# A change to a kernel

A Trainium2 kernel in Tile for eight cores. Each change is traced through the code before it is run; then its result is given, and at the end why.

## The inputs

From the reference program:

~~~python
kernel_name = 'mk_decoder_preln_d1_seqx_r4_b667c4'
~~~

The reference program's inputs, by name, type and shape, before any split over the cores:

~~~text
x: bfloat16 [4, 512, 256]
ctx_1024: bfloat16 [4, 1601, 256]
L0_attn_Wz_f: bfloat16 [256, 256]
L0_attn_bz_f: bfloat16 [256]
L0_attn_Wh_f: bfloat16 [256, 256]
L0_attn_bh_f: bfloat16 [256]
L0_attn_Wz_b: bfloat16 [256, 256]
L0_attn_bz_b: bfloat16 [256]
L0_attn_Wh_b: bfloat16 [256, 256]
L0_attn_bh_b: bfloat16 [256]
L0_attn_W_out: bfloat16 [512, 256]
L0_attn_b_out: bfloat16 [256]
L0_xattn_Wq: bfloat16 [256, 256]
L0_xattn_Wk: bfloat16 [256, 256]
L0_xattn_Wv: bfloat16 [256, 256]
L0_ffn_Wq: bfloat16 [256, 512]
L0_ffn_bq: bfloat16 [512]
L0_ffn_bn_gamma: bfloat16 [64]
L0_ffn_bn_beta: bfloat16 [64]
L0_ffn_sub_key0: bfloat16 [32, 32]
L0_ffn_sub_key1: bfloat16 [32, 32]
L0_ffn_expert_down: bfloat16 [256, 256]
L0_ffn_expert_up: bfloat16 [256, 256]
~~~

## The kernel

This version passes the check below.

~~~python
import contextlib
import ml_dtypes
import numpy as np
import concourse.bass as bass
import concourse.tile as tile
from concourse import mybir
from concourse.kernels.custom_comms.operand import DstId, remote_transfer
from concourse.libnrt import (
    TRN2_NUM_CORES_PER_NODE,
    PhysicalAddress,
    get_dma_mask_from_physical,
    logical_to_physical_core_id,
)
F32 = mybir.dt.float32
BF = mybir.dt.bfloat16
AF = mybir.ActivationFunctionType
ALU = mybir.AluOpType
AX = mybir.AxisListType
NT = 1601
NB = 13
REM = NT - 12 * 128
LN2 = float(np.log(2.0))
GROUP = [list(range(8))]
def input_shard_spec():
    return {
        "x": (("core_a", "core_b"), None, None),
        "ctx_1024": (("core_a", "core_b"), None, None),
        "L0_attn_Wz_f": (None, "hbm"),
        "L0_attn_Wh_f": (None, "hbm"),
        "L0_attn_Wz_b": (None, "hbm"),
        "L0_attn_Wh_b": (None, "hbm"),
        "L0_attn_bz_f": ("hbm",),
        "L0_attn_bh_f": ("hbm",),
        "L0_attn_bz_b": ("hbm",),
        "L0_attn_bh_b": ("hbm",),
    }
def _consts():
    eye = np.eye(128, dtype=np.float32)
    bones = np.zeros((128, 4), np.float32)
    for g in range(4):
        bones[g * 32 : (g + 1) * 32, g] = 1.0
    cb = np.concatenate([eye, bones], axis=1)
    p = np.arange(128)
    fold = (p[:, None] % 64 == p[None, :] % 64).astype(np.float32) / 16.0
    return cb.astype(ml_dtypes.bfloat16), fold
def _arms(tc, engine=mybir.EngineType.Pool):
    for arm in tc.SwitchCoreId([engine], n=4 * TRN2_NUM_CORES_PER_NODE):
        base = arm.logical - arm.logical % 8
        here = base % TRN2_NUM_CORES_PER_NODE
        def peer(r, here=here, arm=arm):
            phys = logical_to_physical_core_id(here + r, arm.node_id_4, trn_type="TRN2")
            pa = PhysicalAddress.from_phys(phys)
            return DstId(rid=pa.rid, pnc=pa.pnc), get_dma_mask_from_physical(arm.pa.phys, phys)
        yield arm.logical % 8, peer
def kernel(tc, ins, outs):
    nc = tc.nc
    out = outs[0]
    pid = nc.partition_id()
    half = pid % 2
    cb_np, fold_np = _consts()
    cb_d = nc.inline_tensor(cb_np, name="cb_tab")
    fold_d = nc.inline_tensor(fold_np, name="fold_tab")
    V, S, P, T = nc.vector, nc.scalar, nc.gpsimd, nc.tensor
    with (
        tc.tile_pool(name="sb", bufs=1) as sb,
        tc.tile_pool(name="wk", bufs=2) as wk,
        tc.tile_pool(name="ps", bufs=4, space=bass.MemoryType.PSUM) as ps,
        tc.tile_pool(name="acc", bufs=4, space=bass.MemoryType.PSUM) as acc,
        contextlib.ExitStack() as stack,
    ):
        def pst(shape, dt=F32):
            return ps.tile(shape, dt, name="b", tag="b")
        def act(t):
            return acc.tile(t, F32, name="a", tag="a")
        hR = sb.tile([128, 2, 256], BF, name="hR")
        alls = sb.tile([128, 8, 2], F32, name="alls")
        every = sb.tile([128, 8, 2, 256], BF, name="every")
        cc = stack.enter_context(
            tc.collective(replica_groups=GROUP, shared_outs=[hR[:], alls[:], every[:]], sems=5)
        )
        stack.enter_context(tc.manual_schedule())
        def kp(ap):
            return ap.rearrange("(k p) e -> p k e", p=128)
        def row(ap):
            return ap.rearrange("(o d) -> o d", o=1)
        load = nc.sync.dma_start
        x = sb.tile([128, 4, 256], BF, name="x")
        for i in range(2):
            load(
                out=x[:, 2 * i : 2 * i + 2],
                in_=ins["x"][0, i * 256 : i * 256 + 256, :].rearrange("(n p) d -> p n d", p=128),
            )
        cbt = sb.tile([128, 132], BF, name="cbt")
        load(out=cbt[:], in_=cb_d[:])
        ident = cbt[:, 0:128]
        bones = cbt[:, 128:132]
        ctx = sb.tile([128, NB, 256], BF, name="ctx")
        c0 = ins["ctx_1024"][0]
        def load_ctx(i):
            load(
                out=ctx[:, 6 * i : 6 * i + 6, :],
                in_=c0[768 * i : 768 * i + 768, :].rearrange("(p n) d -> p n d", n=6),
            )
        load_ctx(0)
        Wz = sb.tile([128, 2, 2, 128], BF, name="Wz")
        Wh = sb.tile([128, 2, 2, 128], BF, name="Wh")
        for d, sfx in ((0, "f"), (1, "b")):
            for W, nm in ((Wz, "Wz"), (Wh, "Wh")):
                load(out=W[:, d], in_=kp(ins[f"L0_attn_{nm}_{sfx}"][:, :]))
        load_ctx(1)
        Wx = sb.tile([128, 3, 2, 256], BF, name="Wx")
        for i, nm in ((0, "Wq"), (1, "Wk")):
            load(out=Wx[:, i], in_=kp(ins[f"L0_xattn_{nm}"][:, :]))
        load(out=ctx[0:REM, 12, :], in_=c0[1536:NT, :])
        load(out=Wx[:, 2], in_=kp(ins["L0_xattn_Wv"][:, :]))
        Wo = sb.tile([128, 2, 2, 256], BF, name="Wo")
        wo4 = ins["L0_attn_W_out"][:, :].rearrange("(d h p) e -> h p d e", d=2, h=2)
        for k in range(2):
            src = half if k == 0 else 1 - half
            load(out=Wo[:, :, k, :], in_=wo4[bass.ds(src, 1)].rearrange("o p d e -> p (o d) e"))
        xo = sb.tile([128, 2, 256], BF, name="xo")
        load(out=xo[:], in_=ins["x"][0, bass.ds(half * 256, 256), :].rearrange("(n p) d -> p n d", p=128))
        keys = sb.tile([128, 32], BF, name="keys")
        for g in range(4):
            load(out=keys[g * 32 : g * 32 + 32, :], in_=ins[f"L0_ffn_sub_key{g % 2}"][:, :])
        Wf = sb.tile([128, 2, 512], BF, name="Wf")
        load(out=Wf[:], in_=kp(ins["L0_ffn_Wq"][:, :]))
        dn = sb.tile([128, 2, 256], BF, name="dn")
        load(out=dn[:], in_=kp(ins["L0_ffn_expert_down"][:, :]))
        up = sb.tile([128, 2, 256], BF, name="up")
        load(out=up[:], in_=kp(ins["L0_ffn_expert_up"][:, :]))
        fold = sb.tile([128, 128], F32, name="fold")
        load(out=fold[:], in_=fold_d[:])
        rows = sb.tile([4, 128], BF, name="rows")
        for i, nm in enumerate(("bz_f", "bz_b", "bh_f", "bh_b")):
            P.dma_start(out=rows[i : i + 1, :], in_=row(ins[f"L0_attn_{nm}"]))
        bo = sb.tile([1, 256], BF, name="bo")
        P.dma_start(out=bo[:], in_=row(ins["L0_attn_b_out"]))
        bq = sb.tile([1, 512], BF, name="bq")
        P.dma_start(out=bq[:], in_=row(ins["L0_ffn_bq"]))
        rows2 = sb.tile([2, 128], BF, name="rows2")
        wrm = sb.tile([128, 512], BF, name="wrm")
        V.memset(wrm[:], 0.0)
        ones = sb.tile([1, 256], BF, name="ones")
        V.memset(ones[:], 1.0)
        cst = sb.tile([128, 4], F32, name="cst")
        V.memset(cst[:, 0:1], 1e-5)
        V.memset(cst[:, 1:2], 0.0)
        V.memset(cst[:, 2:3], 10.0 * LN2)
        eps, zero, ln_half = cst[:, 0:1], cst[:, 1:2], cst[:, 2:3]
        kd = sb.tile([128, 128], BF, name="kd")
        Vp = sb.tile([128, NB, 257], BF, name="Vp")
        V.memset(kd[:], 0.0)
        V.memset(Vp[:, :, 256:257], 1.0)
        def rstd_of(dst, var):
            S.activation(dst, var, AF.Ln, bias=eps)
            S.activation(dst, dst, AF.Exp, bias=zero, scale=-0.5)
        def rnorm_of(dst, ss):
            S.activation(dst, ss, AF.Ln, bias=zero, scale=float(2**20))
            S.activation(dst, dst, AF.Exp, bias=ln_half, scale=-0.5)
        def mm(o, lhsT, rhs, start, stop):
            T.matmul(o, lhsT=lhsT, rhs=rhs, start=start, stop=stop)
        def warm(n):
            w = pst([128, 512])
            for _ in range(n):
                mm(w[:], wrm[:, 0:128], wrm[:], True, True)
        LNEXP = "natural_log_exp_and_others"
        S.preload_act_table_set(LNEXP)
        warm(9)
        st = sb.tile([128, 4, 6], F32, name="st1")
        mv = sb.tile([128, 4, 2], F32, name="mv1")
        rs = sb.tile([128, 4], F32, name="rs1")
        xn = sb.tile([128, 4, 256], BF, name="xn")
        xnT = sb.tile([128, 2, 512], BF, name="xnT")
        for i in range(2):
            for j in (2 * i, 2 * i + 1):
                V.bn_stats(st[:, j], x[:, j])
            for j in (2 * i, 2 * i + 1):
                V.bn_aggr(mv[:, j], st[:, j])
            rstd_of(rs[:, 2 * i : 2 * i + 2], mv[:, 2 * i : 2 * i + 2, 1])
        def norm1(j, eng):
            eng.tensor_scalar(xn[:, j], x[:, j], mv[:, j, 0:1], rs[:, j : j + 1], ALU.subtract, ALU.mult)
        xps = [pst([128, 2, 256], BF) for _ in range(2)]
        def tr1(j):
            for dh in range(2):
                T.transpose(
                    xps[j // 2][:, dh, (j % 2) * 128 : (j % 2) * 128 + 128], xn[:, j, dh * 128 : dh * 128 + 128], ident
                )
        norm1(0, V)
        norm1(1, V)
        norm1(3, P)
        norm1(2, V)
        for j in (0, 1, 2, 3):
            tr1(j)
        for i in range(2):
            V.tensor_copy(xnT[:, :, i * 256 : i * 256 + 256], xps[i][:])
        S.preload_act_table_set("sigmoid_and_others")
        pb = pst([128, 4])
        mm(pb[:], rows[:], ident[0:4, 0:4], True, True)
        bias = sb.tile([128, 4], F32, name="bias")
        bh5 = sb.tile([128, 2], F32, name="bh5")
        V.tensor_copy(bias[:], pb[:])
        V.tensor_scalar(bh5[:], pb[:, 2:4], 0.5, None, ALU.add)
        hT = sb.tile([128, 2, 512], BF, name="hT")
        pks, phs = [], []
        def proj(dr):
            pk, ph = act([128, 512]), act([128, 512])
            for W, p in ((Wz, pk), (Wh, ph)):
                for kt in range(2):
                    mm(p[:], W[:, dr, kt], xnT[:, kt], kt == 0, kt == 1)
            pks.append(pk)
            phs.append(ph)
        ctxT = sb.tile([128, 2, NB * 128], BF, name="ctxT")
        KpT = sb.tile([128, 2, NB * 128], BF, name="KpT")
        def pre_t(j0, jn, dh):
            pt = pst([128, 1024], BF)
            w = 0
            for j in range(jn):
                pr = REM if j0 + j == 12 else 128
                T.transpose(
                    pt[:, j * 128 : j * 128 + pr],
                    ctx[0:pr, j0 + j, dh * 128 : dh * 128 + 128],
                    ident[0:pr, 0:pr],
                )
                w += pr
            return ctxT[:, dh, j0 * 128 : j0 * 128 + w], pt[:, 0:w]
        proj(0)
        proj(1)
        cA = [pre_t(0, 6, dh) for dh in range(2)]
        for o, i in cA:
            V.tensor_copy(o, i)
        zs, sgs, as_, bs = [], [], [], []
        for dr in range(2):
            zs.append(wk.tile([128, 512], BF, name="z"))
            sgs.append(wk.tile([128, 512], BF, name="sg"))
            as_.append(wk.tile([128, 512], F32, name="a"))
            bs.append(wk.tile([128, 512], BF, name="b"))
        u = sb.tile([128, 512], BF, name="u")
        for dr in range(2):
            S.activation(zs[dr][:], pks[dr][:], AF.Sigmoid, bias=bias[:, dr : dr + 1])
            S.activation(sgs[dr][:], phs[dr][:], AF.Sigmoid, bias=bias[:, 2 + dr : 3 + dr])
            P.tensor_scalar(as_[dr][:], zs[dr][:], -1.0, 1.0, ALU.mult, ALU.add)
        S.activation(u[:], phs[1][:], AF.Identity, bias=bh5[:, 1:2])
        def send_h(dr):
            for r, peer in _arms(tc):
                dst, mask = peer(r ^ 1)
                o = (1 - r % 2) * 256
                cc.remote_dma_fused(
                    [
                        remote_transfer(
                            dst_ids=[dst], dma_engine_mask=mask, remote_sem=cc.sems[dr].sem,
                            src=hT[:, dr, o : o + 256], dst=hR[:, dr],
                        )
                    ]
                )
                cc.wait_inc(cc.sems[dr], bin(mask).count("1"), acquire=[hR[:, dr]])
        V.scalar_tensor_tensor(sgs[0][:], phs[0][:], bh5[:, 0:1], sgs[0][:], ALU.add, ALU.max)
        V.tensor_tensor(bs[0][:], zs[0][:], sgs[0][:], ALU.mult)
        V.tensor_tensor_scan(hT[:, 0], as_[0][:], bs[0][:], 0.0, ALU.mult, ALU.add)
        send_h(0)
        V.tensor_tensor(sgs[1][:], u[:], sgs[1][:], ALU.max)
        V.tensor_tensor(bs[1][:], zs[1][:], sgs[1][:], ALU.mult)
        V.tensor_tensor_scan(hT[:, 1], as_[1][:, ::-1], bs[1][:, ::-1], 0.0, ALU.mult, ALU.add)
        send_h(1)
        MT = sb.tile([128, 2, 256], BF, name="MT")
        pm = pst([128, 512])
        for dk in range(2):
            for e in range(2):
                mm(
                    pm[:, dk * 256 : dk * 256 + 256],
                    Wx[:, 1, e, dk * 128 : dk * 128 + 128], Wx[:, 0, e, :], e == 0, e == 1,
                )
        S.copy(MT[:].rearrange("p a b -> p (a b)"), pm[:])
        S.preload_act_table_set(LNEXP)
        for dh in range(2):
            o, i = pre_t(6, 7, dh)
            S.copy(o, i)
        WvT = sb.tile([128, 2, 256], BF, name="WvT")
        pv = pst([128, 2, 256], BF)
        for e in range(2):
            for d in range(2):
                T.transpose(pv[:, d, e * 128 : e * 128 + 128], Wx[:, 2, e, d * 128 : d * 128 + 128], ident)
        V.tensor_copy(WvT[:], pv[:])
        def pre_k(c, w, dq, eng):
            pk = pst([128, 512])
            for dk in range(2):
                mm(pk[:, 0:w], MT[:, dk, dq * 128 : dq * 128 + 128], ctxT[:, dk, c : c + w], dk == 0, dk == 1)
            eng(KpT[:, dq, c : c + w], pk[:, 0:w])
        def pre_v(j0, jn, eng):
            pv = pst([128, 2, 256])
            pr = REM if j0 == 12 else 128
            for j in range(jn):
                t = (j0 + j) * 128
                for d in range(2):
                    mm(pv[0:pr, j], ctxT[:, d, t : t + pr], WvT[:, d], d == 0, d == 1)
            eng(Vp[0:pr, j0 : j0 + jn, 0:256], pv[0:pr, 0:jn])
        pre_k(0, 512, 0, S.copy)
        pre_k(0, 512, 1, V.tensor_copy)
        pre_k(512, 512, 0, S.copy)
        pre_k(512, 512, 1, V.tensor_copy)
        pre_k(1024, 512, 0, S.copy)
        pre_k(1024, 512, 1, S.copy)
        px = act([128, 2, 256])
        for tb in range(2):
            o = px[:, tb]
            mm(o, ident, xo[:, tb], True, False)
            mm(o, ones[:, 0:128], bo[:], False, False)
            for dr in range(2):
                mm(o, hT[:, dr, bass.ds(half * 256 + tb * 128, 128)], Wo[:, dr, 0], False, False)
            for dr in range(2):
                mm(o, hR[:, dr, tb * 128 : tb * 128 + 128], Wo[:, dr, 1], False, dr == 1)
        for dq in range(2):
            pre_k(1536, REM, dq, S.copy)
        def ln_tiles(nm):
            return (
                sb.tile([128, 2, 6], F32, name="st" + nm),
                sb.tile([128, 2, 2], F32, name="mv" + nm),
                sb.tile([128, 2], F32, name="rs" + nm),
                sb.tile([128, 2, 256], BF, name="y" + nm),
                sb.tile([128, 2, 256], BF, name="T" + nm),
            )
        def ln_stats(L, src, tb):
            s, m, r, y, t = L
            V.bn_stats(s[:, tb], src[:, tb])
            V.bn_aggr(m[:, tb], s[:, tb])
            rstd_of(r[:, tb : tb + 1], m[:, tb, 1:2])
        def ln_apply(L, src, tb):
            s, m, r, y, t = L
            V.tensor_scalar(y[:, tb], src[:, tb], m[:, tb, 0:1], r[:, tb : tb + 1], ALU.subtract, ALU.mult)
            p = pst([128, 2, 128], BF)
            for d in range(2):
                T.transpose(p[:, d], y[:, tb, d * 128 : d * 128 + 128], ident)
            return p
        def ln_evict(L, p, tb):
            V.tensor_copy(L[4][:, :, tb * 128 : tb * 128 + 128], p[:])
        L2 = ln_tiles("2")
        ln_stats(L2, px, 0)
        ln_stats(L2, px, 1)
        pre_v(12, 1, S.copy)
        pre_v(0, 2, S.copy)
        p0 = ln_apply(L2, px, 0)
        p1 = ln_apply(L2, px, 1)
        ln_evict(L2, p0, 0)
        ln_evict(L2, p1, 1)
        qT = L2[4]
        PT = sb.tile([128, NB, 256], BF, name="PT")
        po = [act([128, 257]) for _ in range(2)]
        bl = [[12]] + [[j, j + 1] for j in range(0, 12, 2)]
        def dots(blk):
            pr = REM if blk[0] == 12 else 128
            pd = pst([128, 2, 256])
            for i, t in enumerate(blk):
                for d in range(2):
                    mm(pd[0:pr, i], KpT[:, d, t * 128 : t * 128 + pr], qT[:, d], d == 0, d == 1)
            S.activation(
                PT[0:pr, blk[0] : blk[0] + len(blk)], pd[0:pr, 0 : len(blk)], AF.Exp, bias=zero[0:pr], scale=1.0 / 16
            )
        def av(blk, s):
            pr = REM if blk[0] == 12 else 128
            for t in blk:
                mm(po[s][:], PT[0:pr, t, s * 128 : s * 128 + 128], Vp[0:pr, t], t == 12, t == 11)
        ksq = sb.tile([128, 32], F32, name="ksq")
        kss = sb.tile([128, 1], F32, name="kss")
        x2 = sb.tile([128, 2, 256], F32, name="x2")
        dots(bl[0])
        dots(bl[1])
        pre_v(2, 2, V.tensor_copy)
        dots(bl[2])
        pre_v(4, 2, V.tensor_copy)
        av(bl[0], 0)
        dots(bl[3])
        pre_v(6, 2, V.tensor_copy)
        av(bl[1], 0)
        V.tensor_copy(x2[:], px[:])
        dots(bl[4])
        pre_v(8, 2, V.tensor_copy)
        av(bl[2], 0)
        dots(bl[5])
        pre_v(10, 2, V.tensor_copy)
        av(bl[3], 0)
        dots(bl[6])
        for b in bl[4:]:
            av(b, 0)
        V.tensor_tensor(ksq[:], keys[:], keys[:], ALU.mult)
        V.reduce_sum(kss[:], ksq[:], axis=AX.X)
        V.tensor_scalar(kss[:], kss[:], 1e-24, None, ALU.max)
        rnorm_of(kss[:], kss[:])
        for g in range(4):
            s = slice(g * 32, g * 32 + 32)
            V.tensor_scalar(kd[s, s], keys[s, :], kss[s, :], None, ALU.mult)
        x3 = sb.tile([128, 2, 256], F32, name="x3")
        rz = sb.tile([128, 2], F32, name="rz")
        L3 = ln_tiles("3")
        hT3 = L3[4]
        def resid(s):
            V.reciprocal(rz[:, s : s + 1], po[s][:, 256:257])
            V.scalar_tensor_tensor(
                x3[:, s], po[s][:, 0:256], rz[:, s : s + 1], x2[:, s], ALU.mult, ALU.add
            )
            ln_stats(L3, x3, s)
        pqs, pes = [], []
        def queries(s):
            pq = act([128, 4, 128])
            ts = slice(s * 128, s * 128 + 128)
            for hp in range(4):
                mm(pq[:, hp], bq[:, hp * 128 : hp * 128 + 128], ones[:, 0:128], True, False)
                for d in range(2):
                    mm(pq[:, hp], Wf[:, d, hp * 128 : hp * 128 + 128], hT3[:, d, ts], False, d == 1)
            pqs.append(pq)
        def experts(s):
            pe = pst([128, 2, 128])
            ts = slice(s * 128, s * 128 + 128)
            for e in range(2):
                for d in range(2):
                    mm(pe[:, e], dnT[:, d, e * 128 : e * 128 + 128], hT3[:, d, ts], d == 0, d == 1)
            pes.append(pe)
        sq = sb.tile([128, 2, 6], F32, name="stq")
        e2 = sb.tile([128, 2], F32, name="e2")
        resid(0)
        av(bl[0], 1)
        av(bl[1], 1)
        av(bl[2], 1)
        KB = sb.tile([128, 128], BF, name="KB")
        dnT = sb.tile([128, 2, 256], BF, name="dnT")
        pkd = pst([128, 128], BF)
        T.transpose(pkd[:], kd[:], ident)
        pd = pst([128, 2, 256], BF)
        for e in range(2):
            for d in range(2):
                T.transpose(pd[:, d, e * 128 : e * 128 + 128], dn[:, e, d * 128 : d * 128 + 128], ident)
        for b in bl[3:]:
            av(b, 1)
        p0 = ln_apply(L3, x3, 0)
        ln_evict(L3, p0, 0)
        V.tensor_copy(KB[:], pkd[:])
        V.tensor_copy(dnT[:], pd[:])
        queries(0)
        resid(1)
        experts(0)
        V.bn_stats(sq[:, 0], pqs[0][:].rearrange("p a b -> p (a b)"))
        p1 = ln_apply(L3, x3, 1)
        ln_evict(L3, p1, 1)
        queries(1)
        V.bn_stats(sq[:, 1], pqs[1][:].rearrange("p a b -> p (a b)"))
        V.bn_aggr(e2[:], sq[:])
        V.scalar_tensor_tensor(e2[:, 1:2], e2[:, 0:1], e2[:, 0:1], e2[:, 1:2], ALU.mult, ALU.add)
        experts(1)
        for i, nm in enumerate(("bn_gamma", "bn_beta")):
            P.dma_start(
                out=rows2[i : i + 1, :].rearrange("o (k d) -> o k d", k=2),
                in_=row(ins[f"L0_ffn_{nm}"]).unsqueeze(1).broadcast_to([1, 2, 64]),
            )
        cc.remote_dma_broadcast_einops(alls[:], e2[:], remote_sem=cc.sems[2], repeat="R p f -> S p R f")
        cc.wait_inc(cc.sems[2], 16, acquire=[alls[:]])
        pg = pst([128, 2])
        mm(pg[:], rows2[:], ident[0:2, 0:2], True, True)
        gb = sb.tile([128, 3], F32, name="gb")
        V.tensor_copy(gb[:, 0:2], pg[:])
        V.tensor_scalar(gb[:, 2:3], pg[:, 0:1], -1.0, None, ALU.mult)
        G = sb.tile([128, 2, 256], BF, name="G")
        S.preload_act_table_set("gelu_and_others")
        for s in range(2):
            S.activation(G[:, :, s * 128 : s * 128 + 128], pes[s][:], AF.Gelu, bias=zero)
        S.preload_act_table_set(LNEXP)
        pf = pst([128, 8, 2])
        mm(pf[:].rearrange("p a b -> p (a b)"), fold[:], alls[:].rearrange("p a b -> p (a b)"), True, True)
        mb = sb.tile([128, 3], F32, name="mb")
        V.reduce_sum(mb[:, 0:2], pf[:].rearrange("p r f -> p f r"), axis=AX.X)
        V.scalar_tensor_tensor(mb[:, 2:3], mb[:, 0:1], mb[:, 0:1], mb[:, 1:2], ALU.mult, ALU.subtract)
        ab = sb.tile([128, 3], F32, name="ab")
        rb = sb.tile([128, 1], F32, name="rb")
        S.activation(rb[:], mb[:, 2:3], AF.Ln, bias=eps, scale=-1.0)
        S.activation(rb[:], rb[:], AF.Exp, bias=zero, scale=-0.5)
        V.tensor_tensor(ab[:, 2:3], rb[:], gb[:, 2:3], ALU.mult)
        V.tensor_tensor(ab[:, 0:1], rb[:], gb[:, 0:1], ALU.mult)
        V.scalar_tensor_tensor(ab[:, 1:2], mb[:, 0:1], ab[:, 2:3], gb[:, 1:2], ALU.mult, ALU.add)
        qh = sb.tile([128, 2, 4, 128], BF, name="qh")
        qs = sb.tile([128, 2, 4, 128], BF, name="qs")
        fl = "p a b -> p (a b)"
        V.tensor_scalar(
            qh[:, 0].rearrange(fl), pqs[0][:].rearrange(fl), ab[:, 0:1], ab[:, 1:2], ALU.mult, ALU.add
        )
        S.activation(qs[:, 0], pqs[0][:], AF.Square, bias=ab[:, 1:2], scale=ab[:, 0:1])
        S.activation(qh[:, 1], pqs[1][:], AF.Identity, bias=ab[:, 1:2], scale=ab[:, 0:1])
        scs, nns, s1s, rns, m8s = [], [], [], [], []
        def scores(tb):
            sc = act([128, 8, 2, 32])
            nn = pst([128, 16])
            for hp in range(4):
                mm(sc[:, 2 * hp : 2 * hp + 2].rearrange("p a b c -> p (a b c)"), qh[:, tb, hp], KB[:], True, True)
            for hp in range(4):
                mm(nn[:, hp * 4 : hp * 4 + 4], qs[:, tb, hp], bones, True, True)
            scs.append(sc)
            nns.append(nn)
            s1s.append(wk.tile([128, 8, 32], F32, name="s1"))
            rns.append(wk.tile([128, 8, 2], F32, name="rn"))
            m8s.append(wk.tile([128, 8, 2, 8], F32, name="m8"))
        def norms(tb):
            rnf = rns[tb][:].rearrange("p a b -> p (a b)")
            V.tensor_scalar(rnf, nns[tb][:], 1e-24, None, ALU.max)
            rnorm_of(rnf, rnf)
        def tops(tb, s):
            for h in range(8):
                V.max(m8s[tb][:, h, s], scs[tb][:, h, s])
        def bc(ap, n):
            return ap.unsqueeze(2).broadcast_to([128, 8, n])
        u1s, k1s, t4s, P1s = [], [], [], []
        for tb in range(2):
            u1s.append(wk.tile([128, 8, 32], F32, name="u1"))
            k1s.append(wk.tile([128, 8, 32], F32, name="k1"))
            t4s.append(wk.tile([128, 8, 3, 8], F32, name="t4"))
            P1s.append(wk.tile([128, 32, 8], BF, name="P1"))
        def side1(tb):
            u1, k1, rn, m8 = u1s[tb], k1s[tb], rns[tb], m8s[tb]
            P.tensor_tensor(u1[:], s1s[tb][:], bc(m8[:, :, 1, 0], 32), ALU.subtract)
            P.tensor_tensor(u1[:], u1[:], bc(rn[:, :, 1], 32), ALU.mult)
            V.tensor_tensor(k1[:], scs[tb][:, :, 1], bc(m8[:, :, 1, 3], 32), ALU.is_ge)
            S.activation(u1[:], u1[:], AF.Exp, bias=zero)
            P.tensor_tensor(P1s[tb][:].rearrange("p j h -> p h j"), k1[:], u1[:], ALU.mult)
        def side0(tb):
            sc, rn, m8, t4 = scs[tb], rns[tb], m8s[tb], t4s[tb]
            V.tensor_tensor(t4[:, :, 0:2], m8[:], m8[:, :, :, 0:1].broadcast_to([128, 8, 2, 8]), ALU.subtract)
            V.tensor_tensor(t4[:, :, 2], sc[:, :, 0, 0:8], bc(m8[:, :, 0, 0], 8), ALU.subtract)
            V.tensor_tensor(t4[:, :, 0:2], t4[:, :, 0:2], rn[:].unsqueeze(3).broadcast_to([128, 8, 2, 8]), ALU.mult)
            V.tensor_tensor(t4[:, :, 2], t4[:, :, 2], bc(rn[:, :, 0], 8), ALU.mult)
            S.activation(t4[:], t4[:], AF.Exp, bias=zero)
        pws = []
        def weights(tb):
            sc, m8, t4 = scs[tb], m8s[tb], t4s[tb]
            k0 = wk.tile([128, 8, 8], F32, name="k0")
            P0 = wk.tile([128, 8, 8], BF, name="P0")
            Z = wk.tile([128, 8, 2], F32, name="Z")
            R = wk.tile([128, 1], F32, name="R")
            V.tensor_tensor(k0[:], sc[:, :, 0, 0:8], bc(m8[:, :, 0, 3], 8), ALU.is_ge)
            V.reduce_sum(Z[:], t4[:, :, 0:2, 0:4], axis=AX.X)
            V.reciprocal(Z[:], Z[:])
            V.tensor_tensor(k0[:], k0[:], t4[:, :, 2], ALU.mult)
            V.tensor_tensor(k0[:], k0[:], bc(Z[:, :, 0], 8), ALU.mult)
            V.tensor_tensor(P0[:].rearrange("p i h -> p h i"), k0[:], bc(Z[:, :, 1], 8), ALU.mult)
            V.reduce_sum(R[:], k0[:].rearrange("p a b -> p (a b)"), axis=AX.X)
            V.tensor_scalar(R[:], R[:], -1.0, 8.0, ALU.mult, ALU.add)
            prod = wk.tile([128, 8, 32, 8], BF, name="prod")
            pw = pst([128, 2, 128])
            for e in range(2):
                es = slice(e * 4, e * 4 + 4)
                V.tensor_tensor(
                    prod[:, es],
                    P0[:, es].unsqueeze(2).broadcast_to([128, 4, 32, 8]),
                    P1s[tb][:].unsqueeze(1).broadcast_to([128, 4, 32, 8]),
                    ALU.mult,
                )
                if e == 1:
                    V.tensor_tensor(prod[:, 7, 31, 0:1], prod[:, 7, 31, 0:1], R[:], ALU.add)
                for h in range(8):
                    mm(pw[:, e], prod[:, es, :, h].rearrange("p a b -> p (a b)"), ident, h == 0, h == 7)
            pws.append(pw)
        yo = sb.tile([128, 2, 256], BF, name="yo")
        GW = sb.tile([128, 2, 256], BF, name="GW")
        def finish(tb):
            tbs = slice(tb * 128, tb * 128 + 128)
            py = pst([128, 256])
            for e in range(2):
                V.tensor_tensor(GW[:, e, tbs], G[:, e, tbs], pws[tb][:, e], ALU.mult)
                mm(py[:], GW[:, e, tbs], up[:, e], e == 0, e == 1)
            V.tensor_tensor(yo[:, tb], py[:], x3[:, tb], ALU.add)
            for r, peer in _arms(tc):
                if r != 0:
                    dst, mask = peer(0)
                    cc.remote_dma_fused(
                        [
                            remote_transfer(
                                dst_ids=[dst], dma_engine_mask=mask, remote_sem=cc.sems[3 + tb].sem,
                                src=yo[:, tb], dst=every[:, r, tb],
                            )
                        ]
                    )
                else:
                    n = sum(bin(peer(q)[1]).count("1") for q in range(1, 8))
                    cc.wait_inc(cc.sems[3 + tb], n, acquire=[every[:, :, tb]])
            def rows_of(k, b0, b1):
                o = k * 256 + tb * 128
                return out[b0:b1, o : o + 128, :].rearrange("b p d -> p b d")
            for r, _ in _arms(tc, mybir.EngineType.SP):
                if r == 0:
                    nc.sync.dma_start(out=rows_of(0, 0, 1), in_=yo[:, tb : tb + 1, :])
                    nc.sync.dma_start(out=rows_of(0, 1, 4), in_=every[:, 2::2, tb, :])
                    nc.sync.dma_start(out=rows_of(1, 0, 4), in_=every[:, 1::2, tb, :])
        scores(0)
        norms(0)
        S.copy(s1s[0][:], scs[0][:, :, 1, :])
        S.activation(qs[:, 1], pqs[1][:], AF.Square, bias=ab[:, 1:2], scale=ab[:, 0:1])
        scores(1)
        S.copy(s1s[1][:], scs[1][:, :, 1, :])
        tops(0, 1)
        tops(0, 0)
        side1(0)
        side0(0)
        norms(1)
        tops(1, 1)
        weights(0)
        tops(1, 0)
        side1(1)
        side0(1)
        finish(0)
        weights(1)
        finish(1)
~~~

## The check

Each version is built for the chip and then run in the instruction-level simulator with its race detector on. The run must end, and the outputs must be finite and agree with the reference within bounds. A version can fail by a data race, a semaphore race, a deadlock, NaN or inf, wrong values, a read of memory that it has not written, or a refusal by the build. The simulator fills memory that was never written with NaN and refuses most reads of bytes that still belong to an earlier tile. Tile gives a tile its slot at its first write; tiles of one tag take their slots in the order in which the code first writes them, while other ready work may be reordered; a deadlock over slots is found when the kernel is built.

## Change 1, to the kernel above

~~~diff
--- before.py
+++ after.py
@@ -65,7 +65,8 @@
         tc.tile_pool(name="sb", bufs=1) as sb,
         tc.tile_pool(name="wk", bufs=2) as wk,
         tc.tile_pool(name="ps", bufs=4, space=bass.MemoryType.PSUM) as ps,
-        tc.tile_pool(name="acc", bufs=4, space=bass.MemoryType.PSUM) as acc,
+        tc.tile_pool(name="acc", bufs=3, space=bass.MemoryType.PSUM) as acc,
+        tc.tile_pool(name="wps", bufs=1, space=bass.MemoryType.PSUM) as wps,
         contextlib.ExitStack() as stack,
     ):
         def pst(shape, dt=F32):
@@ -75,8 +76,13 @@
         hR = sb.tile([128, 2, 256], BF, name="hR")
         alls = sb.tile([128, 8, 2], F32, name="alls")
         every = sb.tile([128, 8, 2, 256], BF, name="every")
+        Kp = sb.tile([128, 12, 2, 128], BF, name="Kp")
+        Kr = sb.tile([128, 2, REM], BF, name="Kr")
+        Vp = sb.tile([128, NB, 257], BF, name="Vp")
         cc = stack.enter_context(
-            tc.collective(replica_groups=GROUP, shared_outs=[hR[:], alls[:], every[:]], sems=5)
+            tc.collective(
+                replica_groups=GROUP, shared_outs=[hR[:], alls[:], every[:], Kp[:], Kr[:], Vp[:]], sems=7
+            )
         )
         stack.enter_context(tc.manual_schedule())
         def kp(ap):
@@ -94,25 +100,22 @@
         load(out=cbt[:], in_=cb_d[:])
         ident = cbt[:, 0:128]
         bones = cbt[:, 128:132]
-        ctx = sb.tile([128, NB, 256], BF, name="ctx")
+        ctx = sb.tile([128, 7, 256], BF, name="ctx")
         c0 = ins["ctx_1024"][0]
-        def load_ctx(i):
-            load(
-                out=ctx[:, 6 * i : 6 * i + 6, :],
-                in_=c0[768 * i : 768 * i + 768, :].rearrange("(p n) d -> p n d", n=6),
-            )
-        load_ctx(0)
+        load(
+            out=ctx[:, 0:6, :],
+            in_=c0[bass.ds(half * 800, 768), :].rearrange("(p n) d -> p n d", n=6),
+        )
         Wz = sb.tile([128, 2, 2, 128], BF, name="Wz")
         Wh = sb.tile([128, 2, 2, 128], BF, name="Wh")
         for d, sfx in ((0, "f"), (1, "b")):
             for W, nm in ((Wz, "Wz"), (Wh, "Wh")):
                 load(out=W[:, d], in_=kp(ins[f"L0_attn_{nm}_{sfx}"][:, :]))
-        load_ctx(1)
         Wx = sb.tile([128, 3, 2, 256], BF, name="Wx")
-        for i, nm in ((0, "Wq"), (1, "Wk")):
+        for i, nm in ((0, "Wq"), (1, "Wk"), (2, "Wv")):
             load(out=Wx[:, i], in_=kp(ins[f"L0_xattn_{nm}"][:, :]))
-        load(out=ctx[0:REM, 12, :], in_=c0[1536:NT, :])
-        load(out=Wx[:, 2], in_=kp(ins["L0_xattn_Wv"][:, :]))
+        load(out=ctx[0:32, 6, :], in_=c0[bass.ds(half * 800 + 768, 32), :])
+        load(out=ctx[32:33, 6, :], in_=c0[1600:NT, :])
         Wo = sb.tile([128, 2, 2, 256], BF, name="Wo")
         wo4 = ins["L0_attn_W_out"][:, :].rearrange("(d h p) e -> h p d e", d=2, h=2)
         for k in range(2):
@@ -149,7 +152,6 @@
         V.memset(cst[:, 2:3], 10.0 * LN2)
         eps, zero, ln_half = cst[:, 0:1], cst[:, 1:2], cst[:, 2:3]
         kd = sb.tile([128, 128], BF, name="kd")
-        Vp = sb.tile([128, NB, 257], BF, name="Vp")
         V.memset(kd[:], 0.0)
         V.memset(Vp[:, :, 256:257], 1.0)
         def rstd_of(dst, var):
@@ -160,13 +162,13 @@
             S.activation(dst, dst, AF.Exp, bias=ln_half, scale=-0.5)
         def mm(o, lhsT, rhs, start, stop):
             T.matmul(o, lhsT=lhsT, rhs=rhs, start=start, stop=stop)
-        def warm(n):
-            w = pst([128, 512])
+        wt = wps.tile([128, 512], F32, name="wt")
+        def warm(n, w=512):
             for _ in range(n):
-                mm(w[:], wrm[:, 0:128], wrm[:], True, True)
+                mm(wt[:, 0:w], wrm[:, 0:128], wrm[:, 0:w], True, True)
         LNEXP = "natural_log_exp_and_others"
         S.preload_act_table_set(LNEXP)
-        warm(9)
+        warm(10)
         st = sb.tile([128, 4, 6], F32, name="st1")
         mv = sb.tile([128, 4, 2], F32, name="mv1")
         rs = sb.tile([128, 4], F32, name="rs1")
@@ -186,49 +188,45 @@
                 T.transpose(
                     xps[j // 2][:, dh, (j % 2) * 128 : (j % 2) * 128 + 128], xn[:, j, dh * 128 : dh * 128 + 128], ident
                 )
+        ctxT = sb.tile([128, 2, 801], BF, name="ctxT")
+        def pre_t(dh):
+            pt = pst([128, 1024], BF)
+            for j in range(6):
+                T.transpose(pt[:, j * 128 : j * 128 + 128], ctx[:, j, dh * 128 : dh * 128 + 128], ident)
+            return pt
         norm1(0, V)
         norm1(1, V)
-        norm1(3, P)
+        tr1(0)
+        tr1(1)
+        V.tensor_copy(xnT[:, :, 0:256], xps[0][:])
         norm1(2, V)
-        for j in (0, 1, 2, 3):
-            tr1(j)
-        for i in range(2):
-            V.tensor_copy(xnT[:, :, i * 256 : i * 256 + 256], xps[i][:])
+        norm1(3, V)
+        cA0 = pre_t(0)
+        tr1(2)
+        tr1(3)
+        V.tensor_copy(xnT[:, :, 256:512], xps[1][:])
+        cA1 = pre_t(1)
+        V.tensor_copy(ctxT[:, 0, 0:768], cA0[:, 0:768])
         S.preload_act_table_set("sigmoid_and_others")
-        pb = pst([128, 4])
-        mm(pb[:], rows[:], ident[0:4, 0:4], True, True)
-        bias = sb.tile([128, 4], F32, name="bias")
-        bh5 = sb.tile([128, 2], F32, name="bh5")
-        V.tensor_copy(bias[:], pb[:])
-        V.tensor_scalar(bh5[:], pb[:, 2:4], 0.5, None, ALU.add)
         hT = sb.tile([128, 2, 512], BF, name="hT")
         pks, phs = [], []
         def proj(dr):
-            pk, ph = act([128, 512]), act([128, 512])
+            pk = act([128, 512])
+            ph = act([128, 512]) if dr == 0 else pst([128, 512])
             for W, p in ((Wz, pk), (Wh, ph)):
                 for kt in range(2):
                     mm(p[:], W[:, dr, kt], xnT[:, kt], kt == 0, kt == 1)
             pks.append(pk)
             phs.append(ph)
-        ctxT = sb.tile([128, 2, NB * 128], BF, name="ctxT")
-        KpT = sb.tile([128, 2, NB * 128], BF, name="KpT")
-        def pre_t(j0, jn, dh):
-            pt = pst([128, 1024], BF)
-            w = 0
-            for j in range(jn):
-                pr = REM if j0 + j == 12 else 128
-                T.transpose(
-                    pt[:, j * 128 : j * 128 + pr],
-                    ctx[0:pr, j0 + j, dh * 128 : dh * 128 + 128],
-                    ident[0:pr, 0:pr],
-                )
-                w += pr
-            return ctxT[:, dh, j0 * 128 : j0 * 128 + w], pt[:, 0:w]
         proj(0)
+        pb = wt[:, 0:4]
+        mm(pb, rows[:], ident[0:4, 0:4], True, True)
+        bias = sb.tile([128, 4], F32, name="bias")
+        bh5 = sb.tile([128, 2], F32, name="bh5")
+        V.tensor_copy(bias[:], pb)
+        V.tensor_scalar(bh5[:], pb[:, 2:4], 0.5, None, ALU.add)
         proj(1)
-        cA = [pre_t(0, 6, dh) for dh in range(2)]
-        for o, i in cA:
-            V.tensor_copy(o, i)
+        V.tensor_copy(ctxT[:, 1, 0:768], cA1[:, 0:768])
         zs, sgs, as_, bs = [], [], [], []
         for dr in range(2):
             zs.append(wk.tile([128, 512], BF, name="z"))
@@ -271,35 +269,63 @@
                     Wx[:, 1, e, dk * 128 : dk * 128 + 128], Wx[:, 0, e, :], e == 0, e == 1,
                 )
         S.copy(MT[:].rearrange("p a b -> p (a b)"), pm[:])
-        S.preload_act_table_set(LNEXP)
+        pr = pst([128, 2, 64], BF)
         for dh in range(2):
-            o, i = pre_t(6, 7, dh)
-            S.copy(o, i)
+            T.transpose(pr[:, dh, 0:33], ctx[0:33, 6, dh * 128 : dh * 128 + 128], ident[0:33, 0:33])
+        S.copy(ctxT[:, :, 768:801], pr[:, :, 0:33])
         WvT = sb.tile([128, 2, 256], BF, name="WvT")
         pv = pst([128, 2, 256], BF)
         for e in range(2):
             for d in range(2):
                 T.transpose(pv[:, d, e * 128 : e * 128 + 128], Wx[:, 2, e, d * 128 : d * 128 + 128], ident)
-        V.tensor_copy(WvT[:], pv[:])
+        S.copy(WvT[:], pv[:])
         def pre_k(c, w, dq, eng):
             pk = pst([128, 512])
             for dk in range(2):
                 mm(pk[:, 0:w], MT[:, dk, dq * 128 : dq * 128 + 128], ctxT[:, dk, c : c + w], dk == 0, dk == 1)
-            eng(KpT[:, dq, c : c + w], pk[:, 0:w])
+            if c < 768:
+                j, n = c // 128, w // 128
+                eng(Kp[:, j : j + n, dq, :], pk[:, 0:w].rearrange("p (n t) -> p n t", n=n))
+            else:
+                eng(Kr[:, dq, 0:33], pk[:, 0:w])
         def pre_v(j0, jn, eng):
             pv = pst([128, 2, 256])
-            pr = REM if j0 == 12 else 128
+            pr = 33 if j0 == 6 else 128
             for j in range(jn):
                 t = (j0 + j) * 128
                 for d in range(2):
                     mm(pv[0:pr, j], ctxT[:, d, t : t + pr], WvT[:, d], d == 0, d == 1)
-            eng(Vp[0:pr, j0 : j0 + jn, 0:256], pv[0:pr, 0:jn])
-        pre_k(0, 512, 0, S.copy)
-        pre_k(0, 512, 1, V.tensor_copy)
-        pre_k(512, 512, 0, S.copy)
-        pre_k(512, 512, 1, V.tensor_copy)
-        pre_k(1024, 512, 0, S.copy)
-        pre_k(1024, 512, 1, S.copy)
+            o = j0 if j0 < 6 else 12
+            eng(Vp[0:pr, o : o + jn, 0:256], pv[0:pr, 0:jn])
+        for dq in range(2):
+            pre_k(0, 512, dq, S.copy)
+        for dq in range(2):
+            pre_k(512, 256, dq, S.copy)
+        for dq in range(2):
+            pre_k(768, 33, dq, S.copy)
+        S.preload_act_table_set(LNEXP)
+        pre_v(6, 1, V.tensor_copy)
+        pre_v(0, 2, V.tensor_copy)
+        pre_v(2, 2, S.copy)
+        pre_v(4, 2, S.copy)
+        def send_ctx(k):
+            for r, peer in _arms(tc):
+                dst, mask = peer(r ^ 1)
+                if k == 0:
+                    pairs = ((Kp[:, 0:6], Kp[:, 6:12]), (Kr[:, 0, 0:32], Kr[:, 0, 33:65]), (Kr[:, 1, 0:32], Kr[:, 1, 33:65]))
+                else:
+                    pairs = ((Vp[:, 0:6], Vp[:, 6:12]), (Vp[0:32, 12], Vp[33:65, 12]))
+                for a, b in pairs:
+                    cc.remote_dma_fused(
+                        [
+                            remote_transfer(
+                                dst_ids=[dst], dma_engine_mask=mask, remote_sem=cc.sems[5 + k].sem, src=a, dst=b
+                            )
+                        ]
+                    )
+                cc.wait_inc(cc.sems[5 + k], len(pairs) * bin(mask).count("1"), acquire=[b for _, b in pairs])
+        send_ctx(0)
+        send_ctx(1)
         px = act([128, 2, 256])
         for tb in range(2):
             o = px[:, tb]
@@ -309,8 +335,6 @@
                 mm(o, hT[:, dr, bass.ds(half * 256 + tb * 128, 128)], Wo[:, dr, 0], False, False)
             for dr in range(2):
                 mm(o, hR[:, dr, tb * 128 : tb * 128 + 128], Wo[:, dr, 1], False, dr == 1)
-        for dq in range(2):
-            pre_k(1536, REM, dq, S.copy)
         def ln_tiles(nm):
             return (
                 sb.tile([128, 2, 6], F32, name="st" + nm),
@@ -336,8 +360,6 @@
         L2 = ln_tiles("2")
         ln_stats(L2, px, 0)
         ln_stats(L2, px, 1)
-        pre_v(12, 1, S.copy)
-        pre_v(0, 2, S.copy)
         p0 = ln_apply(L2, px, 0)
         p1 = ln_apply(L2, px, 1)
         ln_evict(L2, p0, 0)
@@ -345,49 +367,40 @@
         qT = L2[4]
         PT = sb.tile([128, NB, 256], BF, name="PT")
         po = [act([128, 257]) for _ in range(2)]
-        bl = [[12]] + [[j, j + 1] for j in range(0, 12, 2)]
+        bl = [[j, j + 1] for j in range(0, 12, 2)] + [[12]]
         def dots(blk):
             pr = REM if blk[0] == 12 else 128
             pd = pst([128, 2, 256])
             for i, t in enumerate(blk):
                 for d in range(2):
-                    mm(pd[0:pr, i], KpT[:, d, t * 128 : t * 128 + pr], qT[:, d], d == 0, d == 1)
+                    mm(pd[0:pr, i], Kp[:, t, d] if t < 12 else Kr[:, d], qT[:, d], d == 0, d == 1)
             S.activation(
                 PT[0:pr, blk[0] : blk[0] + len(blk)], pd[0:pr, 0 : len(blk)], AF.Exp, bias=zero[0:pr], scale=1.0 / 16
             )
         def av(blk, s):
             pr = REM if blk[0] == 12 else 128
             for t in blk:
-                mm(po[s][:], PT[0:pr, t, s * 128 : s * 128 + 128], Vp[0:pr, t], t == 12, t == 11)
+                mm(po[s][:], PT[0:pr, t, s * 128 : s * 128 + 128], Vp[0:pr, t], t == 0, t == 12)
         ksq = sb.tile([128, 32], F32, name="ksq")
         kss = sb.tile([128, 1], F32, name="kss")
         x2 = sb.tile([128, 2, 256], F32, name="x2")
-        dots(bl[0])
-        dots(bl[1])
-        pre_v(2, 2, V.tensor_copy)
-        dots(bl[2])
-        pre_v(4, 2, V.tensor_copy)
-        av(bl[0], 0)
-        dots(bl[3])
-        pre_v(6, 2, V.tensor_copy)
-        av(bl[1], 0)
-        V.tensor_copy(x2[:], px[:])
-        dots(bl[4])
-        pre_v(8, 2, V.tensor_copy)
-        av(bl[2], 0)
-        dots(bl[5])
-        pre_v(10, 2, V.tensor_copy)
-        av(bl[3], 0)
-        dots(bl[6])
-        for b in bl[4:]:
-            av(b, 0)
         V.tensor_tensor(ksq[:], keys[:], keys[:], ALU.mult)
         V.reduce_sum(kss[:], ksq[:], axis=AX.X)
         V.tensor_scalar(kss[:], kss[:], 1e-24, None, ALU.max)
+        V.tensor_copy(x2[:], px[:])
+        dots(bl[0])
+        dots(bl[1])
         rnorm_of(kss[:], kss[:])
         for g in range(4):
             s = slice(g * 32, g * 32 + 32)
             V.tensor_scalar(kd[s, s], keys[s, :], kss[s, :], None, ALU.mult)
+        KB = sb.tile([128, 128], BF, name="KB")
+        dnT = sb.tile([128, 2, 256], BF, name="dnT")
+        for i in range(2, 7):
+            dots(bl[i])
+            av(bl[i - 2], 0)
+        av(bl[5], 0)
+        av(bl[6], 0)
         x3 = sb.tile([128, 2, 256], F32, name="x3")
         rz = sb.tile([128, 2], F32, name="rz")
         L3 = ln_tiles("3")
@@ -417,29 +430,24 @@
         sq = sb.tile([128, 2, 6], F32, name="stq")
         e2 = sb.tile([128, 2], F32, name="e2")
         resid(0)
-        av(bl[0], 1)
-        av(bl[1], 1)
-        av(bl[2], 1)
-        KB = sb.tile([128, 128], BF, name="KB")
-        dnT = sb.tile([128, 2, 256], BF, name="dnT")
+        for b in bl:
+            av(b, 1)
         pkd = pst([128, 128], BF)
         T.transpose(pkd[:], kd[:], ident)
         pd = pst([128, 2, 256], BF)
         for e in range(2):
             for d in range(2):
                 T.transpose(pd[:, d, e * 128 : e * 128 + 128], dn[:, e, d * 128 : d * 128 + 128], ident)
-        for b in bl[3:]:
-            av(b, 1)
         p0 = ln_apply(L3, x3, 0)
-        ln_evict(L3, p0, 0)
+        S.copy(hT3[:, :, 0:128], p0[:])
+        queries(0)
+        resid(1)
         V.tensor_copy(KB[:], pkd[:])
         V.tensor_copy(dnT[:], pd[:])
-        queries(0)
-        resid(1)
+        p1 = ln_apply(L3, x3, 1)
+        S.copy(hT3[:, :, 128:256], p1[:])
+        V.bn_stats(sq[:, 0], pqs[0][:].rearrange("p a b -> p (a b)"))
         experts(0)
-        V.bn_stats(sq[:, 0], pqs[0][:].rearrange("p a b -> p (a b)"))
-        p1 = ln_apply(L3, x3, 1)
-        ln_evict(L3, p1, 1)
         queries(1)
         V.bn_stats(sq[:, 1], pqs[1][:].rearrange("p a b -> p (a b)"))
         V.bn_aggr(e2[:], sq[:])
@@ -480,28 +488,33 @@
         V.tensor_scalar(
             qh[:, 0].rearrange(fl), pqs[0][:].rearrange(fl), ab[:, 0:1], ab[:, 1:2], ALU.mult, ALU.add
         )
-        S.activation(qs[:, 0], pqs[0][:], AF.Square, bias=ab[:, 1:2], scale=ab[:, 0:1])
         S.activation(qh[:, 1], pqs[1][:], AF.Identity, bias=ab[:, 1:2], scale=ab[:, 0:1])
-        scs, nns, s1s, rns, m8s = [], [], [], [], []
+        S.activation(qs[:, 0], qh[:, 0], AF.Square, bias=zero)
+        sc0s, sc1s, nns, s1s, rns, m8s = [], [], [], [], [], []
         def scores(tb):
-            sc = act([128, 8, 2, 32])
-            nn = pst([128, 16])
-            for hp in range(4):
-                mm(sc[:, 2 * hp : 2 * hp + 2].rearrange("p a b c -> p (a b c)"), qh[:, tb, hp], KB[:], True, True)
+            sc1 = pst([128, 4, 2, 32])
+            sc0 = pst([128, 4, 2, 32])
+            nn = act([128, 16])
+            kb = KB[:].rearrange("p (h s k) -> p h s k", h=2, s=2)
+            for s, sc in ((1, sc1), (0, sc0)):
+                for hp in range(4):
+                    mm(sc[:, hp], qh[:, tb, hp], kb[:, :, s], True, True)
             for hp in range(4):
                 mm(nn[:, hp * 4 : hp * 4 + 4], qs[:, tb, hp], bones, True, True)
-            scs.append(sc)
+            sc0s.append(sc0[:].rearrange("p a b k -> p (a b) k"))
+            sc1s.append(sc1[:].rearrange("p a b k -> p (a b) k"))
             nns.append(nn)
             s1s.append(wk.tile([128, 8, 32], F32, name="s1"))
             rns.append(wk.tile([128, 8, 2], F32, name="rn"))
             m8s.append(wk.tile([128, 8, 2, 8], F32, name="m8"))
+            S.copy(s1s[tb][:], sc1s[tb])
         def norms(tb):
             rnf = rns[tb][:].rearrange("p a b -> p (a b)")
             V.tensor_scalar(rnf, nns[tb][:], 1e-24, None, ALU.max)
             rnorm_of(rnf, rnf)
-        def tops(tb, s):
-            for h in range(8):
-                V.max(m8s[tb][:, h, s], scs[tb][:, h, s])
+        def tops(tb, s, hs=range(8)):
+            for h in hs:
+                V.max(m8s[tb][:, h, s], (sc0s, s1s)[s][tb][:, h])
         def bc(ap, n):
             return ap.unsqueeze(2).broadcast_to([128, 8, n])
         u1s, k1s, t4s, P1s = [], [], [], []
@@ -514,24 +527,24 @@
             u1, k1, rn, m8 = u1s[tb], k1s[tb], rns[tb], m8s[tb]
             P.tensor_tensor(u1[:], s1s[tb][:], bc(m8[:, :, 1, 0], 32), ALU.subtract)
             P.tensor_tensor(u1[:], u1[:], bc(rn[:, :, 1], 32), ALU.mult)
-            V.tensor_tensor(k1[:], scs[tb][:, :, 1], bc(m8[:, :, 1, 3], 32), ALU.is_ge)
+            V.tensor_tensor(k1[:], s1s[tb][:], bc(m8[:, :, 1, 3], 32), ALU.is_ge)
             S.activation(u1[:], u1[:], AF.Exp, bias=zero)
             P.tensor_tensor(P1s[tb][:].rearrange("p j h -> p h j"), k1[:], u1[:], ALU.mult)
         def side0(tb):
-            sc, rn, m8, t4 = scs[tb], rns[tb], m8s[tb], t4s[tb]
+            sc, rn, m8, t4 = sc0s[tb], rns[tb], m8s[tb], t4s[tb]
             V.tensor_tensor(t4[:, :, 0:2], m8[:], m8[:, :, :, 0:1].broadcast_to([128, 8, 2, 8]), ALU.subtract)
-            V.tensor_tensor(t4[:, :, 2], sc[:, :, 0, 0:8], bc(m8[:, :, 0, 0], 8), ALU.subtract)
+            V.tensor_tensor(t4[:, :, 2], sc[:, :, 0:8], bc(m8[:, :, 0, 0], 8), ALU.subtract)
             V.tensor_tensor(t4[:, :, 0:2], t4[:, :, 0:2], rn[:].unsqueeze(3).broadcast_to([128, 8, 2, 8]), ALU.mult)
             V.tensor_tensor(t4[:, :, 2], t4[:, :, 2], bc(rn[:, :, 0], 8), ALU.mult)
             S.activation(t4[:], t4[:], AF.Exp, bias=zero)
         pws = []
         def weights(tb):
-            sc, m8, t4 = scs[tb], m8s[tb], t4s[tb]
+            sc, m8, t4 = sc0s[tb], m8s[tb], t4s[tb]
             k0 = wk.tile([128, 8, 8], F32, name="k0")
             P0 = wk.tile([128, 8, 8], BF, name="P0")
             Z = wk.tile([128, 8, 2], F32, name="Z")
             R = wk.tile([128, 1], F32, name="R")
-            V.tensor_tensor(k0[:], sc[:, :, 0, 0:8], bc(m8[:, :, 0, 3], 8), ALU.is_ge)
+            V.tensor_tensor(k0[:], sc[:, :, 0:8], bc(m8[:, :, 0, 3], 8), ALU.is_ge)
             V.reduce_sum(Z[:], t4[:, :, 0:2, 0:4], axis=AX.X)
             V.reciprocal(Z[:], Z[:])
             V.tensor_tensor(k0[:], k0[:], t4[:, :, 2], ALU.mult)
@@ -540,7 +553,7 @@
             V.reduce_sum(R[:], k0[:].rearrange("p a b -> p (a b)"), axis=AX.X)
             V.tensor_scalar(R[:], R[:], -1.0, 8.0, ALU.mult, ALU.add)
             prod = wk.tile([128, 8, 32, 8], BF, name="prod")
-            pw = pst([128, 2, 128])
+            pw = act([128, 2, 128])
             for e in range(2):
                 es = slice(e * 4, e * 4 + 4)
                 V.tensor_tensor(
@@ -558,7 +571,7 @@
         GW = sb.tile([128, 2, 256], BF, name="GW")
         def finish(tb):
             tbs = slice(tb * 128, tb * 128 + 128)
-            py = pst([128, 256])
+            py = act([128, 256])
             for e in range(2):
                 V.tensor_tensor(GW[:, e, tbs], G[:, e, tbs], pws[tb][:, e], ALU.mult)
                 mm(py[:], GW[:, e, tbs], up[:, e], e == 0, e == 1)
@@ -586,19 +599,17 @@
                     nc.sync.dma_start(out=rows_of(0, 1, 4), in_=every[:, 2::2, tb, :])
                     nc.sync.dma_start(out=rows_of(1, 0, 4), in_=every[:, 1::2, tb, :])
         scores(0)
+        tops(0, 0)
         norms(0)
-        S.copy(s1s[0][:], scs[0][:, :, 1, :])
-        S.activation(qs[:, 1], pqs[1][:], AF.Square, bias=ab[:, 1:2], scale=ab[:, 0:1])
+        S.activation(qs[:, 1], qh[:, 1], AF.Square, bias=zero)
         scores(1)
-        S.copy(s1s[1][:], scs[1][:, :, 1, :])
         tops(0, 1)
-        tops(0, 0)
         side1(0)
         side0(0)
         norms(1)
+        tops(1, 0)
         tops(1, 1)
         weights(0)
-        tops(1, 0)
         side1(1)
         side0(1)
         finish(0)
~~~

### Trace

1. The diff, in order.
- Pools: `acc` goes from 4 to 3 buffers; new `wps` has 1. PSUM is 4 + 3 + 1 = 8 banks.
- `Kp` [128,12,2,128], `Kr` [128,2,65] and `Vp` become shared outs; `sems=7`.
- Each core loads context rows `half * 800` to +799, plus row 1600.
- `warm` writes a standing tile `wt`; `pb` is a slice of it.
- Transposes of x and ctx interleave; `ctxT` is 801 wide; the second `ph` moves to tag "b".
- `pre_k` and `pre_v` cover 801 tokens; `send_ctx` exchanges the rest on `sems[5]` and `sems[6]`.
- `bl` starts at tile 0 and ends with [12]; `dots` reads `Kp`/`Kr`.
- The L3 evictions go to ScalarE; `KB` and `dnT` are declared earlier.
- Scores split into `sc1`/`sc0` on tag "b"; `nn`, `pw`, `py` go to tag "a".

2. Context tokens. The first load takes 768 rows as `(p n)`, n=6. The second takes rows half*800+768 to +799 into partitions 0..31 of slot 6, and row 1600 enters partition 32. For half=1 the last half row is 1599, so the pair covers 0..1599 once. Does row 1600 count twice? Only `Kr[:, 0, 0:32]`, `Kr[:, 1, 0:32]` and `Vp[0:32, 12]` are sent, so index 32 stays local. It counts once.

3. K and V alignment. `pre_k(0, 512)` gives j=0, n=4; `pre_k(512, 256)` gives j=4, n=2; c=768 writes `Kr[:, dq, 0:33]`. `pre_v(0)`, `(2)`, `(4)` write tiles 0..5, and `pre_v(6, 1)` uses t=768, pr=33, o=12. Remote data fill `Kp[:, 6:12]` with `Vp[:, 6:12]`, and `Kr` columns 33..64 with `Vp` rows 33..64 of tile 12. Key and value indices match, and 65 = REM. Softmax sums do not depend on token order.

4. The small transposes write 33 bf16 columns at offsets 0 and 64 of `pr`. The Trainium skill's PSUM page says an odd 2-byte transpose pairs the last element with zero in its word. That touches column 33 or 97, while the copy reads only 0:33 of each half. Both starts are word aligned.

5. `send_ctx` counts. For k=0 there are three transfers, each raising `sems[5]` by popcount(mask) on the peer, and the wait is `len(pairs) * bin(mask).count("1")`, three times the popcount. For k=1 it is two on `sems[6]`. Could a partial arrival satisfy a wait? The wait equals the whole sum from one sender, so no subset reaches it. Indices 0, 1 serve `send_h`, 2 the statistics, 3 and 4 `finish`, 5 and 6 this. Seven suffices, and none is shared. Both cores of a pair issue their sends before their waits, so neither send needs the other's wait of the same round.

6. The `acquire` lists name every remote range: `Kp[:, 6:12]`, both `Kr[:, d, 33:65]`, `Vp[:, 6:12]`, `Vp[33:65, 12]`. Reads in `dots(bl[3])` onward and in `av` of tiles 6..12 therefore depend on the Pool waits. Local tiles have S and V writers tracked by Tile. The sources are complete before sending: `Vp[:, 0:6]` has columns 0..255 from `pre_v` and column 256 from the memset.

7. `V.memset(Vp[:, :, 256:257], 1.0)` covers tiles 6..12, which the peer also writes, column 256 included. Can the peer's DMA land before or during the local memset? Call the local core B and the peer A. A's Pool stream runs `send_h(0)` and its `wait_inc` on `sems[0]` before `send_ctx(1)`. That wait is met only by B's hidden-state DMA. B's DMA reads `hT[:, 0]`, written by B's `V.tensor_tensor_scan`, which follows the memset on the same VectorE queue. The Trainium skill's PSUM page calls that queue strict FIFO, and the Pool's wait on the scan's completion therefore covers the memset. The chain is memset, scan, B's send, A's wait, A's `send_ctx(1)`. The suspicion closes, and the bytes written are again 1.0.

8. `Kp` and `Kr`: local writes hit tiles 0..5 and columns 0..32; remote writes hit 6..11 and 33..64. No byte has two writers. No local write to a DMA source follows its send.

9. Tag "a", 3 slots, in first-write order: pk0, ph0, pk1, px, po0, po1, pq0, pq1, nn0, nn1, pw0, py0, pw1, py1. px needs pk0 released (the sigmoid); po0 and po1 follow ph0 and pk1, whose last readers precede. pq0 needs px released: `x2` and `ln_apply` come earlier. pq1 needs po0 (read in `resid(0)`), nn0 needs po1 (`resid(1)`). nn1 needs pq0, now last read by `qh[:, 0]` and not by a Square after it; pw0 needs pq1, last read by `qh[:, 1]`. py0 needs nn0 (`norms(0)`), pw1 needs nn1 (`norms(1)`), py1 needs pw0 (`finish(0)`). Every releaser is earlier in the code.

10. Tag "b", 4 slots: xps0, cA0, xps1, cA1, then ph1. ph1 needs xps0, copied before `proj(1)`. pm, pr, pv and the pre_k and pre_v tiles follow with their evictions beside them. Near the end pkd, pd, p0, p1 fill four; pe0 needs a free slot, and `V.tensor_copy(KB...)` frees the one of pkd before `experts(0)`. No later tag-"b" tile exists after `scores(1)`, whose two tiles and those of `scores(0)` fill the four slots, so `sc0` may live until `weights`.

11. `wt`: ten warm matmuls, then `pb` in columns 0:4, then VectorE reads. No PE write follows, so nothing disturbs `bias`.

12. Attention accumulation: `start` at t==0, `stop` at t==12. The s=0 order is av 0..4 inside the loop, then 5, 6; s=1 runs `bl` in order. Each `po[s]` owns a bank, so other groups' starts do not clear its bits. `Kr[:, d]` gives M=65 and `pd[0:65]`, and PT is read over the same 65 rows.

13. Scores: `KB` columns are (h, s, k) with groups of 32, so `kb[:, :, s]` is [128,2,32] and fills `sc[:, hp]`. Flattened (a b) gives eight heads, as before. Side 1 is copied to `s1s` before `tops(0, 1)`; `m8` and `k1` both use the fp32 copy, so the threshold equality is exact. `qs` now squares bf16 `qh`, a rounding-size change in a norm.

14. L3: `S.copy(hT3...)` precedes `queries` and `experts`; `dnT` and `KB` are written before their readers. PSUM operands go only to VectorE and ScalarE. Per partition the enlarged names are outweighed by the smaller `ctx`, `ctxT` and the removed `KpT`.

15. Forecast: no fault stands. The riskiest new access is the remote write into `Vp[:, 6:12]` over bytes the local memset touches; the `wait_inc` on `sems[0]` ahead of `send_ctx`, fed by a send behind the scan, closes it. What remains is how the collective treats local writes to a shared out and 32-partition transfers starting at 33, which the printed lines do not show. A pass is expected.

Verdict before the run: it passes the check (chance of passing: 77 in 100).

### Result

The version failed with a data race.

~~~text
concourse.bass_interp.WorkerRaceCondition: Worker process crashed during simulation: 2 (exit code 1), 3 (exit code 1), 7 (exit code 1)
Worker 2 raised bass_rust.RaceCondition: Multi-core race on Kr_120: prior op issued by core 1, current op issued by core 0 (detected on core 1)
WRITE(Kr_120) without proper synchronization with prior op WRITE(Kr_120) which is core 1 Activation instruction #17, but this WRITE is only synchronized with core 1 Activation instructions through #0.
The two writes touch different bytes of one aligned 4-byte SBUF block, which the hardware read-modify-writes as a unit.
Prior Instruction I-2375 : ACT TensorCopy wait:S[PE_88]>=59 out=[dt.bfloat16@Kr_120_set:[[130, 128], [1, 33]]] in=[dt.float32@b_2372_set:[[512, 128], [1, 33]]]  update:S[Activation_88]++1 layer=timed_kernel
Current Instruction I-2421 :  PL RemoteDMAHostgenTriggerAnt wait:S[Activation_88]>=17 out=[dt.bfloat16@Kr_120_set+33:[[130, 128], [1, 32]]] in=[dt.bfloat16@Kr_120_set:[[130, 128], [1, 32]]] local_sem_update=SyncUpdate(sync_type='semaphore', id=108, ant_name='DMAHOSTGEN0_88', update_mode='sem-add-imm', update_value=16, update_reg=None) dma_engine_masks=[65535] alu_ops=[0] n_srcs=[1] n_dsts=[1] dst_core_ids=[5] dst_routing_ids=[0] dst_write_sems=[106] dst_write_sem_names=['collective_5_88'] src_core_ids=[256] src_read_sems=[256] src_read_sem_names=['']  layer=timed_kernel
Prior Instruction Traceback:
File "kernel.py", line 305, in kernel
pre_k(768, 33, dq, S.copy)
File "kernel.py", line 290, in pre_k
eng(Kr[:, dq, 0:33], pk[:, 0:w])
Current Instruction Traceback:
File "kernel.py", line 327, in kernel
send_ctx(0)
File "kernel.py", line 319, in send_ctx
cc.remote_dma_fused
~~~

## Why change 1 failed

Another version passed the same check. Against the failing version (the hunks that bear on the fault; one other is left out):

~~~diff
--- before.py
+++ after.py
@@ -77,7 +77,7 @@
         alls = sb.tile([128, 8, 2], F32, name="alls")
         every = sb.tile([128, 8, 2, 256], BF, name="every")
         Kp = sb.tile([128, 12, 2, 128], BF, name="Kp")
-        Kr = sb.tile([128, 2, REM], BF, name="Kr")
+        Kr = sb.tile([128, 2, 66], BF, name="Kr")
         Vp = sb.tile([128, NB, 257], BF, name="Vp")
         cc = stack.enter_context(
             tc.collective(
@@ -153,7 +153,9 @@
         eps, zero, ln_half = cst[:, 0:1], cst[:, 1:2], cst[:, 2:3]
         kd = sb.tile([128, 128], BF, name="kd")
         V.memset(kd[:], 0.0)
-        V.memset(Vp[:, :, 256:257], 1.0)
+        V.memset(Vp[:, 0:6, 256:257], 1.0)
+        V.memset(Vp[32:64, 12, 256:257], 1.0)
+        V.memset(Vp[64:65, 12, 256:257], 1.0)
         def rstd_of(dst, var):
             S.activation(dst, var, AF.Ln, bias=eps)
             S.activation(dst, dst, AF.Exp, bias=zero, scale=-0.5)
@@ -287,7 +289,7 @@
                 j, n = c // 128, w // 128
                 eng(Kp[:, j : j + n, dq, :], pk[:, 0:w].rearrange("p (n t) -> p n t", n=n))
             else:
-                eng(Kr[:, dq, 0:33], pk[:, 0:w])
+                eng(Kr[:, dq, 32:65], pk[:, 0:w])
         def pre_v(j0, jn, eng):
             pv = pst([128, 2, 256])
             pr = 33 if j0 == 6 else 128
@@ -312,9 +317,9 @@
             for r, peer in _arms(tc):
                 dst, mask = peer(r ^ 1)
                 if k == 0:
-                    pairs = ((Kp[:, 0:6], Kp[:, 6:12]), (Kr[:, 0, 0:32], Kr[:, 0, 33:65]), (Kr[:, 1, 0:32], Kr[:, 1, 33:65]))
+                    pairs = ((Kp[:, 0:6], Kp[:, 6:12]), (Kr[:, 0, 32:64], Kr[:, 0, 0:32]), (Kr[:, 1, 32:64], Kr[:, 1, 0:32]))
                 else:
-                    pairs = ((Vp[:, 0:6], Vp[:, 6:12]), (Vp[0:32, 12], Vp[33:65, 12]))
+                    pairs = ((Vp[:, 0:6], Vp[:, 6:12]), (Vp[32:64, 12], Vp[0:32, 12]))
                 for a, b in pairs:
                     cc.remote_dma_fused(
                         [
@@ -373,7 +378,7 @@
             pd = pst([128, 2, 256])
             for i, t in enumerate(blk):
                 for d in range(2):
-                    mm(pd[0:pr, i], Kp[:, t, d] if t < 12 else Kr[:, d], qT[:, d], d == 0, d == 1)
+                    mm(pd[0:pr, i], Kp[:, t, d] if t < 12 else Kr[:, d, 0:pr], qT[:, d], d == 0, d == 1)
             S.activation(
                 PT[0:pr, blk[0] : blk[0] + len(blk)], pd[0:pr, 0 : len(blk)], AF.Exp, bias=zero[0:pr], scale=1.0 / 16
             )
~~~

The rule comes from the message, whose pair is an engine's write and a peer's DMA write: two such writes to "different bytes of one aligned 4-byte SBUF block" conflict unless ordered. `Kr` was [128, 2, `REM`] with `REM` = 65, in bf16. Counting from the tile's start, the `dq` = 0 copy to `Kr[:, dq, 0:33]` writes bytes 0 to 65 and the peer's write to `Kr[:, 0, 33:65]` covers 66 to 129. Block 64 to 67 has both writers. Block 128 to 131 is shared too, because the local `dq` = 1 row starts at byte 130.

Nothing orders them. Core 0's send I-2421 waits for its own `Activation_88` count of 17, while it is synchronized with core 1's Activation instructions only "through #0", and core 1's copy I-2375 is #17. `send_ctx` needs only local K values, and `cc.wait_inc` executes nothing by default. The original kernel had no remote writer of K.

The repair cures this pair by layout. With 66 columns a row is 132 bytes: remote 0 to 63, local 64 to 129, the next row from 132. The column order is swapped in both `pre_k` and `send_ctx`, and `dots` reads `0:pr`.

Chip harm is unclear. The Trainium skill's DMA page says transfers below 512 B do read-modify-write, which supports a lost write from these 64-byte runs, but the 4-byte unit comes only from the message.

The trace in hindsight. Step 8 closed too early: "No byte has two writers" is true of `Kp` and `Kr`, yet it assumed byte disjointness suffices. An odd split, 33 bf16 elements or 66 bytes, in a 130-byte row shows the shared words.

Step 7 is false. It let "A's wait" on `sems[0]` hold the Pool before `send_ctx(1)`. Here `cc.wait_inc` by default only declares a count, which later users of the `acquire` buffers await, and `send_ctx` uses neither `hR` nor anything from the peer. The memset `Vp[:, :, 256:257]` was therefore unordered with the peer's writes to tiles 6 to 11 and rows 33 to 64 of tile 12. That is a second fault, likely but not run to a report. Both values are 1.0, but the writes still lack order. The passing version limits the memsets to tiles 0 to 5 and rows 32 to 64 of tile 12, which the peer does not write.

Step 6 likewise speaks of "Pool waits"; the readers themselves wait. Step 15 repeats the error of step 7 where it says that the `wait_inc` on `sems[0]` closes the memset's risk.

To carry over. When a change lets a peer core push into a tile that this core also writes, compute both byte ranges per partition and check that no aligned 4-byte block has both writers. By default, do not count a `cc.wait_inc` as holding the Pool for a later send that uses nothing in its `acquire` list.
